# A change to a kernel

A Trainium2 kernel in raw Bass. Each change is traced through the code before it is run; then its result is given, and at the end why.

## The inputs

The reference program's inputs, by name, type and shape:

~~~text
L0_attn_hidden_states: float32 [8, 256, 128]
L0_attn_in_proj_w: float32 [512, 128]
L0_attn_conv_w: float32 [256, 32, 4]
L0_attn_conv_b: float32 [256]
L0_attn_ln_g: float32 [256]
L0_attn_ln_b: float32 [256]
L0_attn_fc_w: float32 [128, 256]
L0_attn_fc_b: float32 [128]
L0_attn_cproj_w: float32 [256, 128]
L0_attn_cproj_b: float32 [256]
L0_attn_out_w: float32 [128, 256]
L0_ffn_gate_w: float32 [8, 128]
L0_ffn_w1: float32 [8, 128, 352]
L0_ffn_w2: float32 [8, 352, 128]
L0_ffn_w3: float32 [8, 128, 352]
L1_attn_Wqkv: float32 [128, 384]
L1_attn_bqkv: float32 [384]
L1_attn_Wout: float32 [128, 128]
L1_attn_bout: float32 [128]
L1_attn_omega: float32 [8, 32]
L1_ffn_w1_w: float32 [512, 128]
L1_ffn_w1_s: float32 [512]
L1_ffn_w2_w: float32 [512, 128]
L1_ffn_w2_s: float32 [512]
L1_ffn_h1_w: float32 [512, 512]
L1_ffn_h1_s: float32 [512]
L1_ffn_h2_w: float32 [512, 512]
L1_ffn_h2_s: float32 [512]
L1_ffn_w3_w: float32 [128, 512]
L1_ffn_w3_s: float32 [128]
~~~

## The kernel

This version passes the check below. Parts that the changes do not touch are left out, as marked.

~~~python
import numpy as np
import concourse.bass as bass
from concourse import mybir
from contextlib import ExitStack
P = 128
BATCHES, SEQ, D = 8, 256, 128
TOKENS = BATCHES * SEQ
TILES = SEQ // P
INNER, TAPS, GROUPS = 256, 4, 8
PAD = TAPS - 1
EXPERTS, TOP_K, HIDDEN = 8, 2, 352
HIDDEN_TILES = -(-HIDDEN // P)
# ... lines 13 to 59 left out
def steps(engine, count, lag, step, ahead=0, first=0, left=0):
# ... lines 61 to 73 left out
def wait(engine, semaphore, value):
    if not isinstance(value, int) or value > 0:
        engine.wait_ge(semaphore, value)
def build(nc, A, out):
# ... lines 78 to 81 left out
    with ctx:
# ... lines 83 to 117 left out
        before = sb("before", [P, P], bf16)
# ... lines 119 to 155 left out
        stats_h = sb("stats_h", [P, TILES, 6])
        mv_h = sb("mv_h", [P, TILES, 2])
        veps_h = sb("veps_h", [P, TILES])
        rstd_hs = sb("rstd_hs", [P, 2, TILES])
        rstd_h = rstd_hs[:, 0, :]
        top = sb("top", [P, TILES, EXPERTS])
        top_at = sb("top_at", [P, TILES, EXPERTS], u32)
        below = sb("below", [P, TILES, EXPERTS])
        exps = sb("exps", [P, TILES, EXPERTS])
        denom = sb("denom", [P, TILES])
        rdenom = sb("rdenom", [P, TILES])
        chosen = sb("chosen", [P, TILES * TOP_K, EXPERTS])
        either = sb("either", [P, TILES, EXPERTS], bf16)
        earlier = sb("earlier", [P, TILES, EXPERTS], bf16)
        rank_of = sb("rank_of", [P, TILES * TOP_K, EXPERTS])
        row = sb("row", [P, BATCHES, TILES * TOP_K], u32)
        n_tiles_i = sb("n_tiles_i", [P, EXPERTS], i32)
        n_tiles = sb("n_tiles", [P, EXPERTS], i32)
        avail = sb("avail", [P, EXPERTS])
        upto_p = sb("upto_p", [P, EXPERTS, EXPERTS])
        upto = sb("upto", [P, 1 + EXPERTS])
        share = sb("share", [P, EXPERTS])
        taken = sb("taken", [P, 2 * EXPERTS + 1])
        need_i = sb("need_i", [P, EXPERTS], i32)
        need = sb("need", [P, EXPERTS], i32)
        first_share = sb("first_share", [P, EXPERTS])
        upto_2 = sb("upto_2", [P, 1 + 2 * EXPERTS])
        region_2 = sb("region_2", [P, 2 * EXPERTS])
        step_2 = sb("step_2", [P, 2 * EXPERTS])
        expert_i = sb("expert_i", [P, max(PHASE_TILES)], i32)
        region_step = sb("region_step", [P, EXPERTS])
        first_rows = sb("first_rows", [P, max(PHASE_TILES)])
        skip_rows = sb("skip_rows", [P, EXPERTS])
        past, past_rows = (work[:, 3, n * SEQ:n * SEQ + max(PHASE_TILES[:-1]) * EXPERTS].rearrange("p (t e) -> p t e", e=EXPERTS) for n in range(2))
        past_2, past_rows_2 = (work[:, n, 0:PHASE_TILES[-1] * 2 * EXPERTS].rearrange("p (t r) -> p t r", r=2 * EXPERTS) for n in (3, 1))
        ends = sb("ends", [P, EXPERTS], i32)
        expert_f = sb("expert_f", [P, max(PHASE_TILES)])
        start_f = sb("start_f", [P, max(PHASE_TILES)])
        expert_t = sb("expert_t", [P, SLOT_TILES], i32)
        start_t = sb("start_t", [P, SLOT_TILES], i32)
        rooms = (FLY * HIDDEN_TILES * P, FLY * HIDDEN_TILES * P, FLY * HIDDEN, RING * WIDE, TILES * D, FF_TILES * D)
        starts = [sum(rooms[:n]) for n in range(len(rooms) + 1)]
        stage = sb("stage", [P, max(EXPERTS * 2 * HIDDEN, starts[-1])])
        w13 = stage[:, 0:EXPERTS * 2 * HIDDEN].rearrange("p (e c) -> p e c", e=EXPERTS)
        hid_room, hidT_room, act1_room, rows_in, f_res, ff_out = (stage[:, a:b] for a, b in zip(starts, starts[1:]))
        rows_in = rows_in.rearrange("p (j d) -> p j d", d=WIDE)
        ff_out = ff_out.rearrange("p (j d) -> p j d", d=D)
        rT_hi, rT_lo = sb("rT_hi", [P, FLY, P], f32r), sb("rT_lo", [P, FLY, P], f32r)
        rows_ahead = xT_in[:, :, :].rearrange("p b t -> p (b t)")[:, 0:AHEAD * WIDE].rearrange("p (j d) -> p j d", d=WIDE)
        def routed_row(t):
            return rows_ahead[:, t, :] if t < AHEAD else rows_in[:, (t - AHEAD) % RING, :]
        hid, hidT = (r.rearrange("p (j f) -> p j f", j=FLY) for r in (hid_room, hidT_room))
        act1 = act1_room[:, 0:FLY * HIDDEN].rearrange("p (j f) -> p j f", j=FLY)
        got_last = w2[:, :, :, :].rearrange("p e h d -> p (e h d)").rearrange("p (n t k d) -> p n t k d", t=TILES, k=TOP_K, d=D)
        def got(b):
            return got_first[:, b, :, :, :] if b < EARLY_BATCHES else got_last[:, b - EARLY_BATCHES, :, :, :]
        x_kept = rows_by_k[:, :, :, 0, 0:D]
        kvT = hT[:, 0, 1, :].rearrange("p (g c) -> p g c", c=2 * FEATS)
        sum1 = work[:, 0, 0:SEQ].rearrange("p (t d) -> p t d", d=D)
        res2_of = (res, work[:, 0, SEQ:])
        v_rooms = room(xT_in)[:, :, SEQ:].rearrange("p (n t) (g c) -> p n t g c", t=TILES, c=2 * FEATS)
        x2T = work[:, 1, SEQ:]
        rden, att = work[:, 2, SEQ:], work[:, 3, 0:SEQ]
        x2_hi, x2_lo = ([w[:, n, 0:SEQ] for n in range(2)] for w in (xT_hi, xT_lo))
        st = room(x_in)[:, :, 0:SEQ]
        kp = hidT_room[:, 0:TILES * HEADS * FEATS].rearrange("p (t f) -> p t f", t=TILES)
        qp = act1_room[:, 0:HEAD_GROUPS * SEQ].rearrange("p (g t) -> p g t", t=SEQ)
        def over(parts, first, n, k):
            return parts[:, :, :].rearrange("p e c -> p (e c)")[:, first:first + n * k].rearrange("p (n k) -> p n k", k=k)
        x3T_hi, x3T_lo = (over(w, 0, BATCHES, SEQ) for w in (w13_hi, w13_lo))
        a_hi, a_lo = (over(w, TOKENS, FF_TILES, SEQ) for w in (w13_hi, w13_lo))
        g_hi, g_lo = (over(w, TOKENS + FF_TILES * SEQ, FF_TILES, SEQ) for w in (w13_hi, w13_lo))
        def g_rooms(b):
            return (x3T_hi[:, 0:FF_TILES, :], x3T_lo[:, 0:FF_TILES, :]) if isinstance(b, int) and b == BATCHES - 1 else (g_hi, g_lo)
        st_hi, st_lo = (over(w, TOKENS + 2 * FF_TILES * SEQ, 4, SEQ) for w in (w13_hi, w13_lo))
        fi_hi, fi_lo = (over(w, 0, 2, FF) for w in (front_hi, front_lo))
        f_silu = work[:, 0:2, :].rearrange("p n (m t) -> p (n m) t", t=SEQ)
        f_a, f_g = room(x_in)[:, :, 0:SEQ], room(x_in)[:, :, SEQ:]
        f_last = room(xT_in)[:, :, 0:SEQ]
        f_out = work[:, 2, 0:TILES * D]
        odd = sb("odd", [P, 2 * FF_TILES + 1])
        odd_any = sb("odd_any", [P, 2 * FF_TILES + 1])
        odd_i = sb("odd_i", [FEATS, 1], i32)
# ... lines 239 to 244 stand in the diff
            return ps[:, bank + m % 2, m // 2 * SEQ:(m // 2 + 1) * SEQ]
        def second_bank(b, m):
            return ps[:, 4 + (m + 2) % 4, 0:SEQ] if isinstance(b, int) and b == 0 else half_bank(4, m)
        ld = sems("ld", "const bias front x_first x conv w13_a w13_b w2 att ff ff_h0 ff_h1")
        wt = sems("wt", "before memset hid_zero conv_mm front_hi front_lo fc_g conv_b3 cproj_bb small_mm small out_b3 zero_rows moe_hi moe_lo att_hi att_lo ff_hi ff_lo fi_hi fi_lo ff_out odd_any odd_mm odd_i")
        g0 = sems("g0", "x_hi x_lo front gate h mv rstd pre tr pre_tr hT fc mid out res"
                  " mv1 rstd1 x1 kept x1_tr x1T logits choice below exps weigh score"
                  " rank_mm added place row carry sent_0 sent_1 sent_2")
        sent_of = [g0[f"sent_{k}"] for k in range(PHASES)]
        carrier = sems("carrier", "dve pool")
        tb = sems("tb", "ends step ready rest")
        mo = sems("mo", "tr hi lo up act1 hid hid_tr hidT down out stored_ahead")
        mo_out = [ctx.enter_context(nc.semaphore(f"mo_stored{j}")) for j in range(FLY)]
        mo_in = [ctx.enter_context(nc.semaphore(f"mo_loaded{j}")) for j in range(FLY)]
        at_got = [ctx.enter_context(nc.semaphore(f"at_got{b}")) for b in range(BATCHES)]
        at = sems("at", "ones sum1 res mv rstd x2 tr x2T lo qk st st_hi st_lo v_mm v_tok"
                  " kf kp qf qp kv_mm kv nd rden att out bout3 tiny3"
                  " res3 mv3 rstd3 x3 tr3 x3_hi x3_lo")
        ff = sems("ff", "in_mm silu act a_hi a_lo g1 g_hi g_lo g2 h1_mm h2_mm out_mm res mv rstd out stored")
        block = ctx.enter_context(nc.Block())
        def loaded(engine, table, first, count, most):
            return nc.values_load_multi_w_load_instructions(table[0:1, bass.ds(first, count)], engines=(engine,),
                                                            min_val=0, max_val=most, skip_runtime_bounds_check_because="the table is built within these bounds")[1]
        @block.sync
        def _(sp):
            for tile, src in ((w_h, "w_h"), (conv_bd, "conv_bd")):
                sp.dma_start(tile[:, :, :], A[src]).then_inc(ld["front"], 16)
            sp.dma_start(xT_in[:, 0, :], A["xT"][:, 0, :]).then_inc(ld["x_first"], 16)
            for tile, src in ((fc_wT, "fc_wT"), (cproj, "cproj"), (out_wT, "out_wT")):
                sp.dma_start(tile[:, :, :], A[src]).then_inc(ld["conv"], 16)
            sp.dma_start(xT_in[:, 1:, :], A["xT"][:, 1:, :]).then_inc(ld["x"], 16)
            sp.dma_start(x_in[:, :, :], A["x_tok"]).then_inc(ld["x"], 16)
            for half, sem in enumerate((ld["w13_a"], ld["w13_b"])):
                part = slice(half * EXPERTS // 2, (half + 1) * EXPERTS // 2)
                sp.dma_start(w13[:, part, :], A["w13"][:, part, :]).then_inc(sem, 16)
            sp.dma_start(w2[:, :, :, :], A["w2"]).then_inc(ld["w2"], 16)
            sp.dma_start(routed[EXPERTS * REGION:ROWS, :], A["pad"][EXPERTS * P:, :]).then_inc(wt["zero_rows"], 16)
            for tile, src in ((qk_w, "qk_w"), (omega, "omega")):
                sp.dma_start(tile[:, :, :], A[src]).then_inc(ld["att"], 16)
            for tile, src in ((qk_b, "qk_b"), (wv, "wv"), (bv, "bv"), (wout, "wout"), (bout, "bout")):
                sp.dma_start(tile[:, :], A[src]).then_inc(ld["att"], 16)
            sp.dma_start(ff_s[:, :, :], A["ff_s"]).then_inc(ld["ff"], 16)
            sp.dma_start(ff_out_s[:, :], A["ff_out_s"]).then_inc(ld["ff"], 16)
            sp.wait_ge(wt["conv_mm"], 2)
            sp.dma_start(ff_in[:, :, :], A["ff_in"]).then_inc(ld["ff"], 16)
            def load_rows(first, count):
                start = loaded(mybir.EngineType.SP, start_t, first, count, ROWS - P)
                for k in range(count):
                    t = first + k
                    wait(sp, mo["tr"], t - FLY + 1)
                    if t >= AHEAD:
                        v = t - AHEAD
                        wait(sp, mo_out[(v - RING) % FLY], 16 * ((v - RING) // FLY + 1))
                    sp.dma_start(routed_row(t), routed[bass.ds(start[k], P), :]).then_inc(mo_in[t % FLY], 16)
            def pads(first, count):
                end = loaded(mybir.EngineType.SP, ends, first, count, EXPERTS * REGION)
                for k in range(count):
                    e = first + k
                    sp.dma_start(routed[bass.ds(end[k], P), :], A["pad"][e * P:(e + 1) * P, :]).then_inc(wt["zero_rows"], 16)
            sp.wait_ge(g0["x_lo"], BATCHES)
            for phase in range(PHASES - 1):
                sp.wait_ge(tb["ready"], phase + 1)
                batches = PHASE_ENDS[phase] - (PHASE_ENDS[phase - 1] if phase else 0)
                sp.wait_ge(sent_of[phase], 16 * TILES * TOP_K * batches)
                for t in range(PHASE_FIRST[phase], PHASE_FIRST[phase + 1], FLY):
                    if t >= AHEAD - 2 * FLY:
                        sp.wait_ge(tb["ends"], 1)
                        pads(EXPERTS // 2 if t == AHEAD - FLY else 0, EXPERTS // 2)
                    load_rows(t, FLY)
            sp.wait_ge(wt["moe_lo"], EXPERTS)
            sp.dma_start(ff_out[:, :, :], A["ff_out"]).then_inc(ld["ff"], 16)
            sp.wait_ge(g0["res"], BATCHES)
            sp.dma_start(ff_h[0], A["ff_h"][:, 0:FF_TILES, :]).then_inc(ld["ff_h0"], 16)
            sp.wait_ge(tb["ready"], PHASES)
            sp.wait_ge(sent_of[PHASES - 1], 16 * TILES * TOP_K * (BATCHES - PHASE_ENDS[-2]))
            sp.wait_ge(wt["zero_rows"], 16 * (EXPERTS + 1))
            by_token = answers[0:TOKENS * TOP_K, :].rearrange("(b t p k) d -> b p t (k d)", t=TILES, p=P, k=TOP_K)
            def load_answers(b):
                sp.dma_start(got(b).rearrange("p t k d -> p t (k d)"), by_token[b]).then_inc(at_got[b], 16)
            for t in range(AHEAD, SLOT_TILES - FLY, FLY):
# ... lines 325 to 348 left out
        def _(pool):
# ... lines 350 to 354 left out
            def inverse_root(sem_mv, sem, n, mv_, veps_, rstd_, tiles):
                pool.wait_ge(sem_mv, 2 * n)
                wait(pool, sem, 2 * n - 2)
                nc.gpsimd.tensor_tensor(veps_[:, 0:tiles], mv_[:, 0:tiles, 1], eps[:, 0:tiles], ALU.add).then_inc(sem, 1)
# ... lines 359 to 373 left out
            def norm_root(b):
                if live(b, BATCHES):
                    wait(pool, g0["pre"], b - 1)
                    inverse_root(g0["mv"], g0["rstd"], b + 1, mv_h, veps_h, rstd_hs[:, b % 2, :], TILES)
# ... lines 378 to 459 left out
            def answers_sum(b):
                if live(b, BATCHES):
                    pool.wait_ge(at_got[b], 16)
                    wait(pool, at["res"], b)
                    nc.gpsimd.tensor_tensor(sum1[:, :, :], got(b)[:, :, 0, :], got(b)[:, :, 1, :], ALU.add).then_inc(at["sum1"], 1)
# ... lines 465 to 478 left out
            def x3_root(b):
                if live(b, BATCHES):
                    inverse_root(at["mv3"], at["rstd3"], b + 1, mv_h, veps_h, rstd_h, TILES)
# ... lines 482 to 535 left out
        def _(act):
# ... lines 537 to 676 left out
            def high_x3(b):
                if live(b, BATCHES):
                    act.wait_ge(at["tr3"], b + 1)
                    nc.scalar.activation(x3T_hi[:, b, :], ps[:, 0, SEQ:], ACT.Copy).then_inc(at["x3_hi"], 1)
# ... lines 681 to 758 left out
        def _(dve):
            V = nc.vector
            def by_tile(rows):
                return rows.rearrange("p (t d) -> p t d", d=D)
# ... lines 763 to 776 left out
            def moments(src, stats_, mv_, tiles, width, sem, n):
                row_sums(src, stats_, tiles, width, sem)
                row_moments(stats_, mv_, tiles, sem, n)
# ... lines 780 to 785 left out
            def normalise_rows(b, src, mv_, rstd_, sem):
                for t in range(TILES):
                    last = V.scalar_tensor_tensor(x_kept[:, b, t, :], src[:, t * D:(t + 1) * D], mv_[:, t, 0:1],
                                                  rstd_[:, t:t + 1].to_broadcast([P, D]), ALU.subtract, ALU.mult)
                last.then_inc(sem, 1)
            V.memset(earlier[:, :, :], 0.0).then_inc(wt["before"], 1)
            dve.wait_ge(ld["const"], 16)
            V.tensor_copy(before[:, :], const[:, C_BEFORE:C_BEFORE + P]).then_inc(wt["before"], 1)
# ... lines 794 to 802 left out
            V.tensor_copy(first_rows[:, :], const[:, C_ROW:C_ROW + max(PHASE_TILES)]).then_inc(wt["before"], 1)
# ... lines 804 to 832 left out
            def small_weights():
                dve.wait_ge(wt["small_mm"], 4)
                V.scalar_tensor_tensor(fc_g[:, :, :], ps[:, 2, 0:D].unsqueeze(1).to_broadcast([P, 2, D]), -1.0 / INNER, fc_g[:, :, :],
                                       ALU.mult, ALU.add).then_inc(wt["fc_g"], 1)
                V.tensor_copy(mid_out[:, :], ps[:, 4, 0:D]).then_inc(wt["small"], 1)
                V.tensor_tensor(fc_bias[:, :], ps[:, 6, 0:1], fc_b[:, :], ALU.add).then_inc(wt["small"], 1)
# ... lines 839 to 864 left out
            def mark_both(b):
                dve.wait_ge(g0["choice"], 4 * b + 3)
                wait(dve, g0["rank_mm"], b)
                V.tensor_tensor(either[:, :, :], by_choice[:, :, 0, :], by_choice[:, :, 1, :], ALU.add).then_inc(g0["choice"], 1)
            def add_first(b):
                dve.wait_ge(g0["choice"], 4 * b + 4)
                wait(dve, g0["carry"], b)
                V.tensor_tensor(earlier[:, 1, :], earlier[:, 0, :], either[:, 0, :], ALU.add).then_inc(g0["added"], 1)
            count_ps = [ps[:, n, AT_COUNT:AT_COUNT + EXPERTS] for n in ROUTE_BANK]
            def read_counts(b):
                phase = PHASE_ENDS.index(b + 1)
                if phase == 0:
                    dve.wait_ge(wt["before"], 10)
                    V.tensor_scalar(need_i[:, :], count_ps[b], float(P - 1), None, ALU.add).then_inc(tb["rest"], 1)
                else:
                    dve.wait_ge(tb["step"], TABLE_STEPS * phase)
                if b == BATCHES - 1:
                    V.tensor_tensor(ends[:, :], count_ps[b], base, ALU.add).then_inc(tb["ends"], 1)
                V.tensor_scalar(n_tiles_i[:, :], count_ps[b], float(P - 1) if b == BATCHES - 1 else 0.0, None, ALU.add).then_inc(tb["step"], 1)
# ... lines 884 to 898 left out
            def list_tiles(phase):
# ... lines 900 to 904 left out
                V.scalar_tensor_tensor(skip_rows[:, :], share[:, :], -float(P), region_step[:, :], ALU.mult, ALU.add).then_inc(tb["step"], 1)
# ... lines 906 to 914 left out
                V.tensor_tensor(start_t[:, mine], start_f[:, 0:n], first_rows[:, 0:n], ALU.add).then_inc(tb["ready"], 1)
                V.tensor_tensor(taken[:, 0:EXPERTS], taken[:, 0:EXPERTS], share[:, :], ALU.add).then_inc(tb["step"], 1)
# ... lines 917 to 919 left out
                V.tensor_scalar(first_rows[:, :], const[:, C_TILE:C_TILE + max(PHASE_TILES)], taken[:, 0:1], float(P), ALU.add,
                                ALU.mult).then_inc(tb["step"], 1)
                dve.wait_ge(tb["step"], at + 7)
                V.tensor_scalar(region_step[:, :], region_step[:, :], float(P), float(REGION), ALU.mult, ALU.add).then_inc(tb["step"], 1)
            def first_shares():
# ... lines 925 to 932 left out
                V.tensor_tensor(taken[:, EXPERTS:2 * EXPERTS], taken[:, 0:EXPERTS], first_share[:, :], ALU.add).then_inc(tb["rest"], 1)
            def first_steps():
# ... lines 935 to 942 left out
                V.scalar_tensor_tensor(step_2[:, :], step_2[:, :], float(P), region_2[:, :], ALU.mult, ALU.add).then_inc(tb["rest"], 1)
            def share_rest():
# ... lines 945 to 952 left out
                V.scalar_tensor_tensor(step_2[:, EXPERTS:], share[:, :], -float(P), step_2[:, EXPERTS:], ALU.mult, ALU.add).then_inc(tb["step"], 1)
# ... lines 954 to 956 left out
                V.tensor_scalar(upto_2[:, EXPERTS + 1:], upto_2[:, EXPERTS + 1:], upto_2[:, EXPERTS:EXPERTS + 1], None, ALU.add).then_inc(tb["step"], 1)
            def list_rest():
# ... lines 959 to 973 left out
                V.tensor_tensor(start_t[:, mine], start_f[:, 0:n], first_rows[:, 0:n], ALU.add).then_inc(tb["ready"], 1)
            def place(b):
# ... lines 976 to 981 left out
                V.tensor_tensor(earlier[:, 0, :], earlier[:, 1, :], either[:, 1, :], ALU.add).then_inc(g0["carry"], 1)
# ... lines 983 to 993 left out
            def weigh_and_place(b):
# ... lines 995 to 1004 left out
                V.tensor_tensor(earlier[:, 0, :], earlier[:, 1, :], either[:, 1, :], ALU.add).then_inc(g0["carry"], 1)
# ... lines 1006 to 1033 left out
            def residual(b):
# ... lines 1035 to 1038 left out
                V.tensor_tensor(res_of[b % 2][:, 0:SEQ], ps[:, 7, 0:SEQ], x_in[:, b, :], ALU.add).then_inc(g0["res"], 1)
# ... lines 1040 to 1042 left out
            def first_norm(b):
                dve.wait_ge(g0["rstd1"], 2 * (b + 1))
                for t in range(TILES):
                    last = V.tensor_scalar(x_kept[:, b, t, :], res_of[b % 2][:, t * D:(t + 1) * D], mv_of[b % 2][:, t, 0:1],
# ... lines 1047 to 1057 left out
            def gate_and_moments(b):
                gated(b)
                dve.wait_ge(g0["h"], b + 1)
                row_sums(h_flat, stats_h, TILES, INNER, g0["mv"])
                wait(dve, g0["rstd"], 2 * b)
                row_moments(stats_h, mv_h, TILES, g0["mv"], b + 1)
# ... lines 1064 to 1142 left out
            list_rest()
            gated_row(5)
            turned_row(3)
            def odd_part(n, lo):
                V.reduce_max(odd[:, n:n + 1], lo.bitcast(u32), axis=AX.X).then_inc(wt["odd_any"], 1)
            def expert_step(t):
                low_row(t)
                gated_row(t - 1)
                turned_row(t - 3)
                if t - 1 in SPLIT_AT:
                    r = SPLIT_AT.index(t - 1)
                    dve.wait_ge(wt["ff_hi"], r + 1)
                    V.tensor_tensor(fh_lo[:, r, :], ff_h[r // FF_TILES][:, r % FF_TILES, :], fh_hi[:, r, :].bitcast(fp32),
                                    ALU.subtract).then_inc(wt["ff_lo"], 1)
                if t - 2 in SPLIT_AT:
                    r = SPLIT_AT.index(t - 2)
                    dve.wait_ge(wt["ff_lo"], r + 1)
                    odd_part(r, fh_lo[:, r, :])
                if t == 31:
                    dve.wait_ge(wt["fi_lo"], 1)
                    odd_part(2 * FF_TILES, fi_lo.rearrange("p k o -> p (k o)"))
            for t in range(7, 36):
                expert_step(t)
            def odd_weights():
                dve.wait_ge(wt["odd_any"], 2 * FF_TILES + 1)
                V.tensor_scalar(odd_any[:, :], odd[:, :], 0.0, None, ALU.not_equal).then_inc(wt["odd_any"], 1)
            def odd_count():
                dve.wait_ge(wt["odd_mm"], 1)
                V.tensor_reduce(odd_i[:, :], ps[0:FEATS, 0, 0:2 * FF_TILES + 1], axis=AX.X, op=ALU.max).then_inc(wt["odd_i"], 1)
            def high_parts(b, part):
                if live(b, BATCHES):
                    dve.wait_ge(at["st"], 2 * b + part + 1)
                    wait(dve, at["qf"] if part else at["kf"], b)
                    if b == 0:
                        dve.wait_ge(mo["up"], SLOT_TILES)
                    n = slice(0, 2) if part else slice(2, 4)
                    V.tensor_copy(st_hi[:, n, :], st[:, n, :]).then_inc(at["st_hi"], 1)
            def x2_residual(b):
                if live(b, BATCHES):
                    dve.wait_ge(at["sum1"], b + 1)
                    wait(dve, at["x2"], b - 1)
                    V.tensor_tensor(by_tile(res2_of[b % 2][:, :]), sum1[:, :, :], x_kept[:, b, :, :], ALU.add).then_inc(at["res"], 1)
            def x2_moments(b):
                if live(b, BATCHES):
                    dve.wait_ge(at["res"], b + 1)
                    moments(res2_of[b % 2], stats_of[b % 2], mv_of[b % 2], TILES, D, at["mv"], b + 1)
            def x2_norm(b):
                if live(b, BATCHES):
                    dve.wait_ge(at["rstd"], 2 * b + 2)
                    normalise_rows(b, res2_of[b % 2], mv_of[b % 2], rstd_of[b % 2], at["x2"])
            def biased_v(b):
                if live(b, BATCHES):
                    if b == 0:
                        dve.wait_ge(at["ones"], 2)
                    dve.wait_ge(at["v_mm"], b + 1)
                    wait(dve, at["kv_mm"], b - 1)
                    by_group = "p (t g c) -> p t g c"
                    for t in range(TILES):
                        last = V.tensor_tensor(v_rooms[:, b % 2, t, :, 0:FEATS],
                                               ps[:, 2, t * D:(t + 1) * D].rearrange("p (g c) -> p g c", c=FEATS),
                                               bv[:, :].rearrange("p (g c) -> p g c", c=FEATS), ALU.add)
                    last.then_inc(at["v_tok"], 1)
            def own_sums(b):
                if live(b, BATCHES):
                    dve.wait_ge(at["kv_mm"], b + 1)
                    wait(dve, at["nd"], b)
                    V.tensor_tensor(kvT[:, :, :], ps[:, 1, 0:2 * P].rearrange("p (g c) -> p g c", c=2 * FEATS),
                                    const[:, C_KVMASK:C_IOTA].unsqueeze(1).to_broadcast([P, HEAD_GROUPS, 2 * FEATS]), ALU.mult).then_inc(at["kv"], 1)
            def inverse_sums(b):
                if live(b, BATCHES):
                    dve.wait_ge(at["nd"], b + 1)
                    wait(dve, at["att"], b)
                    V.reciprocal(rden, ps[:, 3, SEQ:]).then_inc(at["rden"], 1)
            def attended(b):
                if live(b, BATCHES):
                    dve.wait_ge(at["rden"], b + 1)
                    wait(dve, at["out"], b)
                    V.tensor_tensor(att, ps[:, 3, 0:SEQ], rden, ALU.mult).then_inc(at["att"], 1)
            def x3_residual(b):
                if live(b, BATCHES):
# ... lines 1223 to 1237 stand in the diff
                    V.tensor_tensor(x3T_lo[:, b, :], ps[:, 0, SEQ:], x3T_hi[:, b, :].bitcast(fp32), ALU.subtract).then_inc(at["x3_lo"], 1)
            def attention_step(s):
                x3_residual(s - 6)
                high_parts(s - 4, 1)
                x3_moments(s - 6)
                low_x3(s - 7)
                x2_residual(s)
                inverse_sums(s - 5)
                high_parts(s - 3, 0)
                attended(s - 5)
                x3_norm(s - 6)
                x2_moments(s)
                x2_norm(s - 1)
                biased_v(s - 3)
                own_sums(s - 4)
            def mlp_first(i, tiles=range(FF_TILES)):
                for m in tiles:
                    if live(i, BATCHES):
                        n = FF_TILES * i + m
                        dve.wait_ge(ff["silu"], n + 1)
                        wait(dve, ff["a_lo"], FF_TILES * i if isinstance(i, int) and i == 2 else n - FF_TILES + 1)
                        V.scalar_tensor_tensor(f_a[:, m, :], ps[:, first_bank(i, m), SEQ:], ff_s[:, 1, m:m + 1],
                                               f_silu[:, m, :], ALU.mult, ALU.mult).then_inc(ff["act"], 1)
            def shared_low_parts(b):
                for m in range(FF_TILES // 2, FF_TILES):
                    dve.wait_ge(ff["a_hi"], FF_TILES * b + m + 1)
                    V.tensor_tensor(a_lo[:, m, :], f_a[:, m, :], a_hi[:, m, :].bitcast(fp32), ALU.subtract).then_inc(ff["a_lo"], 1)
            def mlp_rest(i):
                b = i - 3
                if live(b, BATCHES):
                    dve.wait_ge(ff["out_mm"], b + 1)
                    wait(dve, ff["out"], b)
                    out_rows = ps[:, 0:TILES, 0:D] if isinstance(b, int) and b == BATCHES - 1 else by_tile(ps[:, 0, 0:TILES * D])
                    V.tensor_tensor(by_tile(f_res), out_rows, x_kept[:, b, :, :], ALU.add).then_inc(ff["res"], 1)
                    dve.wait_ge(ff["res"], b + 1)
                    moments(f_res, stats, mv, TILES, D, ff["mv"], b + 1)
                    dve.wait_ge(ff["rstd"], 2 * b + 2)
                    wait(dve, ff["stored"], 16 * b)
                    normalise(f_out, f_res, mv, rstd, TILES, D, ff["out"])
                low_parts_of_second(i - 1)
                high_parts_of_first(i)
                if isinstance(i, int) and i == BATCHES - 1:
                    shared_low_parts(i)
            def low_parts_of_second(b, tiles=range(FF_TILES)):
                for m in tiles:
                    if live(b, BATCHES):
                        n = FF_TILES * b + m
                        dve.wait_ge(ff["g1"], n + 1)
                        if not isinstance(b, int) or b < BATCHES - 1:
                            wait(dve, ff["h2_mm"], FF_TILES * b)
                        hi, lo = g_rooms(b)
                        split(hi[:, m, :], lo[:, m, :], f_g[:, m, :], ff["g_hi"], ff["g_lo"], n + 1)
            def parts_of_first(i):
                for m in range(FF_TILES):
                    dve.wait_ge(ff["act"], FF_TILES * i + m + 1)
                    split(a_hi[:, m, :], a_lo[:, m, :], f_a[:, m, :], ff["a_hi"], ff["a_lo"], FF_TILES * i + m + 1)
            def high_parts_of_first(i, tiles=range(FF_TILES)):
                for m in tiles:
                    if live(i, BATCHES):
                        n = FF_TILES * i + m
                        dve.wait_ge(ff["act"], n + 1)
                        wait(dve, ff["h1_mm"], FF_TILES * i)
                        V.tensor_copy(a_hi[:, m, :], f_a[:, m, :]).then_inc(ff["a_hi"], 1)
            def mlp_step(i):
                mlp_first(i)
                mlp_rest(i)
            expert_step(36)
            x2_residual(0)
            expert_step(37)
            x2_moments(0)
            expert_step(38)
            x2_residual(1)
            x2_norm(0)
            expert_step(39)
            x2_moments(1)
            expert_step(40)
            x2_norm(1)
            expert_step(41)
            x2_residual(2)
            high_parts(0, 0)
# ... lines 1318 to 1353 left out
        def _(pe):
# ... lines 1355 to 1440 left out
            def x1_transposes(b):
# ... lines 1442 to 1444 left out
                for t in range(TILES):
                    last = transpose(ps[:, ROUTE_BANK[b], t * P:(t + 1) * P], x_kept[:, b, t, :], ident)
# ... lines 1447 to 1570 left out
            def x2_transposes(b):
                if live(b, BATCHES):
# ... lines 1573 to 1578 left out
                    for t in range(TILES):
                        last = transpose(ps[:, 6, t * P:(t + 1) * P], x_kept[:, b, t, :], ident)
# ... lines 1581 to 1630 left out
            def query_products(b):
                if live(b, BATCHES):
# ... lines 1633 to 1636 left out
                    wait(pe, at["res3"], b)
# ... lines 1638 to 1654 left out
            def x3_transposes(b):
                if live(b, BATCHES):
                    pe.wait_ge(at["x3"], b + 1)
# ... lines 1658 to 1660 left out
                    for t in range(TILES):
                        last = transpose(ps[:, 0, SEQ + t * P:SEQ + (t + 1) * P], x_kept[:, b, t, :], ident)
                    last.then_inc(at["tr3"], 1)
# ... lines 1664 to 1781 left out
            def mlp(exact):
# ... lines 1783 to 1787 left out
                pe.wait_ge(at["res3"], BATCHES)
# ... lines 1789 to 1901 left out
~~~

## The check

Each version is built for the chip and then run in the instruction-level simulator with its race detector on. The run must end, and the outputs must be finite and agree with the reference within bounds. A version can fail by a data race, a semaphore race, a deadlock, NaN or inf, wrong values, a read of memory that it has not written, or a refusal by the build. The simulator fills memory that was never written with NaN and refuses most reads of bytes that still belong to an earlier tile.

## Change 1, to the kernel above

~~~diff
--- before.py
+++ after.py
@@ -239,6 +239,8 @@
         ps = ctx.enter_context(nc.psum_tensor("ps", [P, 8, 512], fp32))
         in_bank, opening_bank = (1, 2, 3, 1), (1, 2, 6, 7)
         front_ps = (ps[:, 0:2, :], ps[:, 2:4, :])
+        def x3_rows(b):
+            return ps[:, 0, 0:SEQ] if b < BATCHES - 1 else f_res
         def first_bank(i, m):
             return opening_bank[m] if isinstance(i, int) and i == 0 else in_bank[m]
         def half_bank(bank, m):
@@ -1223,15 +1225,17 @@
                     dve.wait_ge(at["out"], b + 1)
                     dve.wait_ge(at["x2"], b + 1)
                     wait(dve, at["x3"], b)
-                    V.tensor_tensor(by_tile(f_res), by_tile(ps[:, 3, 0:SEQ]), x_kept[:, b, :, :], ALU.add).then_inc(at["res3"], 1)
+                    if b < BATCHES - 1:
+                        wait(dve, at["tr3"], b)
+                    V.tensor_tensor(by_tile(x3_rows(b)), by_tile(ps[:, 3, 0:SEQ]), x_kept[:, b, :, :], ALU.add).then_inc(at["res3"], 1)
             def x3_moments(b):
                 if live(b, BATCHES):
                     dve.wait_ge(at["res3"], b + 1)
-                    moments(f_res, stats_h, mv_h, TILES, D, at["mv3"], b + 1)
+                    moments(x3_rows(b), stats_h, mv_h, TILES, D, at["mv3"], b + 1)
             def x3_norm(b):
                 if live(b, BATCHES):
                     dve.wait_ge(at["rstd3"], 2 * b + 2)
-                    normalise_rows(b, f_res, mv_h, rstd_h, at["x3"])
+                    normalise_rows(b, x3_rows(b), mv_h, rstd_h, at["x3"])
             def low_x3(b):
                 if live(b, BATCHES):
                     dve.wait_ge(at["x3_hi"], b + 1)
~~~

### Trace

1. Hunk by hunk.
   - Hunk 1 adds `x3_rows(b)`: `ps[:, 0, 0:SEQ]` (PSUM bank 0, columns 0 to 255, all partitions) for b = 0 to 6, and SBUF `f_res` for b = 7.
   - Hunk 2, `x3_residual`, adds a wait for `at["tr3"]` >= b when b < 7 and changes the output to `x3_rows(b)`.
   - Hunk 2, `x3_moments` and `x3_norm`, reads `x3_rows(b)` in place of `f_res`. No increment changes.

2. Is `b` a Python integer in `b < BATCHES - 1`? `x2_residual` indexes the tuple `res2_of[b % 2]`, and `high_parts` tests `b == 0` plainly, so the attention steps run on Python integers. `live` guards each use. `f_res` and `ps` are both defined before any call.

3. Are the operands legal? The residual reads bank 3 and SBUF `x_kept` and writes fp32 to bank 0: one PSUM tensor input, and a 4-byte write. `normalise_rows` reads one PSUM tensor, a [P, 1] scalar and a broadcast SBUF `rstd_h`. The moments take one source. The slices `t * D` stay within 256 columns, 1 KiB of the 2 KiB bank. Legal.

4. Are the bytes written before being read? The residual increments `res3`; moments wait `res3` >= b+1; norm waits `rstd3` >= 2b+2, which follows from `mv3`. For b = 7 all three functions name `f_res`. Names agree on every trip.

5. Who else uses bank 0 in this stage? PE: `transpose(ps[:, 0, SEQ + t * P:...], x_kept[...])`, then `tr3`. ACT: `act.wait_ge(at["tr3"], b + 1)` and a Copy of `ps[:, 0, SEQ:]` into `x3T_hi`, then `x3_hi`. DVE: `low_x3`, reading `ps[:, 0, SEQ:]`. Columns 256 to 511 belong to them, so bytes are disjoint. The bank is the same, and so are all four quadrants. The Trainium skill's PSUM page states that two different engines on one bank and quadrant collide even at disjoint columns, so each pair needs an order.

6. DVE against PE. Trip b = 0: the residual waits for no `tr3`; the transposes of batch 0 wait `x3` >= 1, which follows the norm's last read. Trip b = 1: `tr3` >= 1 puts the residual after the transposes of batch 0. Trip b = 6: `tr3` >= 6, likewise. The transposes of batch b again need `x3` >= b+1. The new wait closes this pair.

7. DVE against ACT. Trip b = 1 is DVE step s = 7. Its first call is `x3_residual(1)`, with waits `out` >= 2, `x2` >= 2, `x3` >= 1 and `tr3` >= 1. ACT's `high_x3(0)` waits for the very same `tr3` >= 1. That one increment releases both: ACT reads bank 0 columns 256 to 511 while DVE writes columns 0 to 255. Does a DVE wait for `x3_hi` come first? `low_x3(0)` holds `dve.wait_ge(at["x3_hi"], b + 1)`, but `attention_step` calls `low_x3(s - 7)` after `x3_residual(s - 6)`, `high_parts` and `x3_moments`. That wait is too late for the residual's write and also for the moments' reads, since `high_parts` waits only for `st` and `qf`.

8. Could another wait imply it? `x3` >= 1 and `x2` >= 2 are increments from DVE itself. `out` >= 2 comes after the `att` of batch 1, which DVE issues in step 6 before `x3_norm(0)`; the copy of batch 0 can only begin after that norm and its transposes. The tail of step 6 waits for `v_mm` and `kv_mm`; the ACT work feeding those is left out, and no printed line places `high_x3(0)` before it. Trip b = 4 (s = 10) repeats this with `high_x3(3)`, and trip b = 6 with `high_x3(5)`. For b = 7 the residual goes to SBUF, so the problem ends there.

9. Remaining places. The MLP's `pe.wait_ge(at["res3"], BATCHES)` follows `x3_norm(6)` in DVE's FIFO, and that norm's completion reaches the transposes through `x3`. Can the `tr3` wait hang? `low_x3` already needed `tr3` through `x3_hi` slightly later in the same step; PE's step order, and whether `query_products` precedes `x3_transposes`, is left out, so this stays open. Earlier PE users of bank 0 before b = 0 are also left out.

10. Weighing: the printed lines leave `high_x3(b-1)` and `x3_residual(b)` unordered on one bank from b = 1 to 6, both started by one `tr3` value. An unseen PE order could make a hang, but nothing printed shows it. The forecast is a PSUM bank conflict between ACT's read and DVE's write of bank 0, reported as a data race.

Verdict before the run: it fails with a data race (chance of passing: 14 in 100).

### Result

The version failed with a data race.

~~~text
PsumBankConflict: PSUM bank conflict (core 0): Activation READ(ps) and the earlier DVE WRITE(ps) both use PSUM bank 0, partitions 0-31, and nothing orders them: the earlier instruction is DVE instruction #550 and engine Activation is only synchronized with DVE instructions through #540.
Prior Instruction I-3411 : DVE TensorTensor wait:S[at_tr3]>=1 out=[dt.float32@ps_set:[[4096, 128], [1, 256]]] in=[dt.float32@ps_set+1536:[[4096, 128], [1, 256]], dt.float32@sb_rows_of_set+520:[[4160, 128], [260, 2], [1, 128]]] op=AluOpType.add  update:S[at_res3]++1
Current Instruction I-1867 : ACT Activation wait:S[at_tr3]>=1 out=[dt.float32r@sb_w13_hi_set:[[5632, 128], [1, 256]]] in=[dt.float32@ps_set+256:[[4096, 128], [1, 256]], 0, 1, 0] func=ActivationFunctionType.Copy  update:S[at_x3_hi]++1
~~~

## Trying a fix

Step 7 found this: DVE #550, I-3411, is `x3_residual(1)` and I-1867 is `high_x3(0)`, both released by `at_tr3` >= 1. The repair must make the residual wait for ACT's `x3_hi` >= b, which also covers the transposes; the moments and norm follow in order.

~~~diff
--- before.py
+++ after.py
@@ -1227,5 +1227,5 @@
                     wait(dve, at["x3"], b)
                     if b < BATCHES - 1:
-                        wait(dve, at["tr3"], b)
+                        wait(dve, at["x3_hi"], b)
                     V.tensor_tensor(by_tile(x3_rows(b)), by_tile(ps[:, 3, 0:SEQ]), x_kept[:, b, :, :], ALU.add).then_inc(at["res3"], 1)
             def x3_moments(b):
~~~

`x3_hi` >= b follows ACT's read of batch b-1, itself behind `tr3` >= b, so both engines have left bank 0. The new risk is a deadlock. At `high_x3(0)` ACT was not synchronized with #550, so nothing ahead of it depended on that residual; later trips likely keep this order. An unseen user of bank 0, such as the product read by `odd_count`, may still collide or overwrite columns 0 to 255. A pass is likelier. Chance of passing: 77 in 100.

The patched version passed the check.

The pass confirms that waiting for `x3_hi` orders the residual's write behind ACT's copy and that this wait does not deadlock; the patched version was not run on a chip. It cures the fault and keeps the move into bank 0. It gives up the overlap of `high_x3(b-1)` with `x3_residual(b)`, which the shared bank forbids anyway. The forecast's order of later trips and its unseen user of bank 0 were guesses at left-out lines.

## Why change 1 failed

The rule that decides the case is in the Trainium skill's PSUM page: two different engines on one bank and quadrant must be ordered, even at disjoint columns. Before the change the residual went to SBUF `f_res`, so within an attention step DVE touched bank 0 only in `low_x3`, behind its wait for `x3_hi`. That page reports errors and wrong data on trn2 for overlapping accesses, so a chip run could be harmed.

The trace in hindsight. The forecast of the failure was right, and step 7 decided it; its count of steps and batches holds.

Step 8 rested partly on left-out ACT lines, and the message settles it for the trip it names. Step 7's remark on the moments' reads also rests on left-out lines, those that increment `st` and `qf`; the message names only the residual's write. Step 9 left a possible hang open. The patched version waits for `x3_hi`, which itself needs `tr3`, at the same place and ends, so neither wait hangs there. The doubt about earlier PE users of bank 0 is settled for the checker by that pass.

To carry over. When a buffer moves into the free half of a PSUM bank, list every engine that uses the other half, and see that each of its reads and writes is ordered before or after each new access of another engine in the same quadrant. Where the new access comes second, it must wait for the completion of the last such use; a wait on the producer's semaphore that also releases that reader orders nothing between the two.
